# A change to a kernel

A Trainium2 kernel in raw Bass. Each change is traced through the code before it is run; then its result is given, and at the end why.

## The inputs

The reference program's inputs, by name, type and shape:

~~~text
x: float32 [2, 2048, 512]
condB_tauraws: float32 [2]
cond_256: float32 [2, 128]
condB_bn2: float32 [2]
cond_1024: float32 [2, 512]
itok_B_0_30: int32 [2]
itok_B_0_8: int32 [2]
itok_B_0_7: int32 [2]
L0_cond_tau_ctx: float32 []
L0_cond_Wg: float32 [512, 1024]
L0_cond_bg: float32 [512]
L0_cond_Wn1: float32 [128, 512]
L0_cond_bn1: float32 [128]
L0_cond_Wsoma: float32 [512, 512]
L0_cond_bsoma: float32 [512]
L0_cond_Wtemp: float32 [512, 512]
L0_cond_btemp: float32 [512]
L0_cond_Wout: float32 [512, 512]
L0_cond_gamma: float32 [512]
L0_cond_beta: float32 [512]
L1_cond_W: float32 [32, 512, 512]
L1_cond_b: float32 [32, 512]
L2_cond_W1: float32 [10, 512, 128]
L2_cond_b1: float32 [10, 128]
L2_cond_W2: float32 [10, 128, 512]
L2_cond_b2: float32 [10, 512]
L2_cond_gamma: float32 [10, 512]
L2_cond_beta: float32 [10, 512]
L3_cond_weight: float32 [8, 512, 512]
L3_cond_bias: float32 [8, 512]
~~~

## The kernel

This version passes the check below. Parts that the changes do not touch are left out, as marked.

~~~python
from contextlib import ExitStack
import concourse.bass as bass
from concourse import mybir
P = 128
BLK = 512
ALU = mybir.AluOpType
ACT = mybir.ActivationFunctionType
F32 = mybir.dt.float32
F32R = mybir.dt.float32r
I32 = mybir.dt.int32
U16 = mybir.dt.uint16
EPS = 1e-5
# ... lines 13 to 15 left out
def residual_chain_kernel(nc: bass.Bass, t: dict, out: bass.AP):
    B, SEQ, E = t["x"].shape
    NC = E // P
    NBLK = B * SEQ // BLK
    PER_SEQ = SEQ // BLK
    TILES = BLK // P
    D = t["condB_tauraws"].shape[0]
    H = t["L0_cond_Wn1"].shape[0]
    A = t["L2_cond_W1"].shape[2]
    LAST = NBLK - 1
    assert NC == 4 and TILES == 4 and D == 2 and B == 2 and H == P and A == P and NBLK == 8
# ... lines 27 to 32 left out
    with ExitStack() as ctx:
        def sb(name, shape, dt=F32):
            return ctx.enter_context(nc.sbuf_tensor(name, shape, dt))
        def sem(name):
            return ctx.enter_context(nc.semaphore(name))
        wg_h, wg_l = sb("wg_h", [P, 2 * NC, E], F32R), sb("wg_l", [P, 2 * NC, E], F32R)
# ... lines 39 to 41 left out
        wn1_h, wn1_l = sb("wn1_h", [P, NC, H], F32R), sb("wn1_l", [P, NC, H], F32R)
        wn2_h, wn2_l = sb("wn2_h", [P, D], F32R), sb("wn2_l", [P, D], F32R)
        x_tok = sb("x_tok", [P, 2, E])
        x_h, x_l = sb("x_h", [P, NC, BLK], F32R), sb("x_l", [P, NC, BLK], F32R)
        x_t = sb("x_t", [P, NC, BLK])
# ... lines 47 to 62 left out
        col_bn2 = sb("col_bn2", [P, 1])
        col_two = sb("col_two", [P, 1])
        col_wn2 = sb("col_wn2", [P, D])
        blend = sb("blend", [P, D, NC])
        dblend = sb("dblend", [P, D, NC])
        w_blend = sb("w_blend", [P, D, NC])
        taus = sb("taus", [P, 1 + D])
        alpha = sb("alpha", [P, 1 + D])
        carry = sb("carry", [P, 1 + D, NC])
        keep = sb("keep", [P, 2])
        stats = sb("stats", [P, TILES, 6])
        mv = sb("mv", [P, TILES, 2])
        rstd = sb("rstd", [P, TILES])
        nbias = sb("nbias", [P, TILES])
        newton = sb("newton", [P, 3, TILES])
        const = sb("const", [P, 4, TILES])
        l2names = ["b1", "lb1", "b2", "gamma2", "beta2", "b1b2", "beta_b2"]
        seq = {n: sb("seq_" + n, [P, B, NC]) for n in l2names}
        idx = sb("idx", [1, 8], I32)
        pt = [ctx.enter_context(nc.psum_tensor(f"pt{i}", [P, 512], F32)) for i in range(2)]
        pc = [ctx.enter_context(nc.psum_tensor(f"pc{i}", [P, 512], F32)) for i in range(2)]
        pm = [ctx.enter_context(nc.psum_tensor(f"pm{i}", [P, 512], F32)) for i in range(4)]
        u_bank = [pt[1], pc[0], pc[1], pt[1]]
        v_bank = [pc[0], pc[1], pt[1], pc[0]]
        s_bank = [pc[1], pt[1], pc[0], pc[1]]
        x_in = [sem(f"x_in{s}") for s in range(2)]
        x_turned, x_spread = sem("x_turned"), sem("x_spread")
        first_in = [sem(f"first_in{s}") for s in range(2)]
        mod_out, mod_in = sem("mod_out"), sem("mod_in")
        xt_out, n_out = sem("xt_out"), sem("n_out")
        small_in, wide_in = sem("small_in"), sem("wide_in")
        weight_in = [sem(f"weight_in{n}") for n in range(6)]
        idx_in = sem("idx_in")
        l1_in = [[sem(f"l1_in{b}{half}") for half in range(2)] for b in range(B)]
        l2_in, l3_in = ([sem(f"{n}{b}") for b in range(B)] for n in ("l2_in", "l3_in"))
        lw_in, b3_in = sem("lw_in"), sem("b3_in")
        yn_in, yx_in = sem("yn_in"), sem("yx_in")
        out_done = [sem(f"out_done{s}") for s in range(2)]
        setup_done, setup_v = sem("setup_done"), sem("setup_v")
        consts_v, consts_a = sem("consts_v"), sem("consts_a")
# ... lines 103 to 110 stand in the diff
                             "blended", "temp_lo", "ln_stats", "ln_mv"))
        ctx_carry, tr_carry, pool_step, ln_rstd = (
            sem(n) for n in ("ctx_carry", "tr_carry", "pool_step", "ln_rstd"))
        (ty_done, l1_mm, tn_done, w1_mm, xx_mm, l3_mm) = (
            sem(n) for n in ("ty_done", "l1_mm", "tn_done", "w1_mm", "xx_mm", "l3_mm"))
        (y_hi, x2_hi, x2_all, relu_done, hid_hi, n2_act, n2_dve, x3_hi) = (
            sem(n) for n in ("y_hi", "x2_hi", "x2_all", "relu_done", "hid_hi", "n2_act", "n2_dve", "x3_hi"))
        (y_sum, y_lo, x2_lo, hid_lo, ln2_stats, ln2_mv, x3_sum, x3_lo, out_ready) = (
            sem(n) for n in ("y_sum", "y_lo", "x2_lo", "hid_lo", "ln2_stats", "ln2_mv", "x3_sum", "x3_lo",
                             "out_ready"))
        ln2_rstd, stats_seen = sem("ln2_rstd"), sem("stats_seen")
        l1_hi, l1_lo, l2_hi, l2_lo, l3_hi, l3_lo = (
            sem(n) for n in ("l1_hi", "l1_lo", "l2_hi", "l2_lo", "l3_hi", "l3_lo"))
        l1_eye, l3_eye, l3_turned, bias_done = (sem(n) for n in ("l1_eye", "l3_eye", "l3_turned", "bias_done"))
        def l1_w(b):
            return (wg_h[:, 0:NC, :], wg_l[:, 0:NC, :]) if b == 0 else (wo_h[:, :, :], wo_l[:, :, :])
        def w1_w(b):
            if b == 0:
                return wn1_h[:, :, :], wn1_l[:, :, :]
            return tuple(w[:, 1, :].rearrange("p (k a) -> p k a", k=NC) for w in (ws_h, ws_l))
        def w2_w(b):
            return ws_h[:, 2 * b, :], ws_l[:, 2 * b, :]
        def l3_w(b):
            return (wg_h[:, NC:2 * NC, :], wg_l[:, NC:2 * NC, :]) if b == 0 else (wt_h[:, :, :], wt_l[:, :, :])
        l1_raw = [x_t, stage_b]
        l2_raw = [mod[:, :, :], stage_b[:, 0:2, :]]
        l3_raw = stage_b[:, :, :]
        def adapter_parts(b):
            return [(l2_raw[b][:, 0, :].rearrange("p (k a) -> p k a", k=NC),) + w1_w(b),
                    (l2_raw[b][:, 1, :],) + w2_w(b)]
        def n_tile(i, k):
            return (x_planes if isinstance(i, int) and i == 1 else x_pairs)[:, k, :]
        def x2_parts_of(i):
            return (t_h, t_l) if isinstance(i, int) and i == 0 else (s_h, s_l)
        pairs16 = x_pairs[:, :, :].rearrange("p k q -> p (k q)").bitcast(U16).rearrange("p (g q) -> p g q", q=BLK)
        planes16 = x_planes[:, :, :].rearrange("p k q -> p (k q)").bitcast(U16).rearrange(
            "p (c w q) -> p c w q", w=2, q=BLK)
        words16 = x_t[:, :, :].rearrange("p k q -> p (k q)").bitcast(U16).rearrange("p (c q w) -> p c q w", w=2, q=BLK)
        block = ctx.enter_context(nc.Block())
        def tile_of(tiles, i, j):
# ... lines 151 to 161 left out
        WN1, WGC, WGX, WSOMA, WTEMP, WOUT = range(6)
        W_COUNT = [1, 4, 4, 4, 4, 4]
        W_SCALE = [1.0, 1.0, 1.0, 1.0, 1.0, 0.5]
        W_BEFORE = [sum(W_COUNT[:n]) for n in range(6)]
        BEHIND_U = [[(WGX, [0])], [(WGX, [1, 2])], [(WGX, [3])], []]
        BEHIND_V = [[(WSOMA, [0, 1])], [(WSOMA, [2, 3])], [(WTEMP, [0, 1])], [(WTEMP, [2, 3])]]
        def w_dest(n, k):
            if n == WN1:
                return (w[:, :, :].rearrange("p a b -> p (a b)") for w in (wn1_h, wn1_l))
            h, lo, at = [None, (wg_h, wg_l, NC), (wg_h, wg_l, 0), (ws_h, ws_l, 0), (wt_h, wt_l, 0),
# ... lines 172 to 177 left out
        def n2_bank(j, c):
            return [pc[0], pc[1], pt[1], pt[0]][c] if last_block(j) else pt[c % 2]
        def l3_bank(j, k):
            if isinstance(j, int) and j == NBLK - 2:
                return [pm[0], pm[1], pt[1], pt[0]][k]
            return [pm[0], pm[1], pm[2], pm[3] if last_block(j) else pt[0]][k]
# ... lines 184 to 186 left out
        def _(sp):
            def load_weight(n):
                _, src, raw = L0W[n]
                if n == WTEMP:
                    sp.wait_ge(w_turned, W_BEFORE[WGC] + 4)
                if n == WOUT:
                    sp.wait_ge(w_turned, W_BEFORE[WTEMP] + 4)
                sp.dma_start(raw[:, :, :], src).then_inc(weight_in[n], 16)
# ... lines 195 to 200 left out
            def spread_x(i):
                sp.wait_ge(x_turned, i * 16)
                after(sp, x_woven, (i - 1) * NC)
# ... lines 204 to 207 left out
            def spread_mod(i):
                sp.wait_ge(mod_t, i + 1)
# ... lines 210 to 212 left out
            def store_xt(i):
                if isinstance(i, int) and i == 0:
                    sp.wait_ge(xcopy, TILES)
                else:
                    sp.wait_ge(x_woven, i * NC)
                sp.dma_start(block_of(xt_scratch, i), x_t[:, :, :]).then_inc(xt_out, 16)
            def store_n(j):
                sp.wait_ge(ln_out, j * TILES + TILES)
# ... lines 221 to 223 left out
            load_weight(WN1)
            load_weight(WGC)
            load_weight(WGX)
            load_weight(WSOMA)
            with nc.allow_non_contiguous_dma(reason="bias columns, a few hundred words"):
                sp.dma_start(col_bn1[:, :], t["L0_cond_bn1"].rearrange("(p k) -> p k", k=1)).then_inc(small_in, 16)
                for n, src in (("bsoma", "L0_cond_bsoma"), ("bg", "L0_cond_bg"), ("btemp", "L0_cond_btemp"),
                               ("gamma", "L0_cond_gamma"), ("beta", "L0_cond_beta")):
                    sp.dma_start(cols[n][:, :], t[src].rearrange("(k p) -> p k", p=P)).then_inc(small_in, 16)
# ... lines 233 to 250 left out
            which = [sp.value_load(idx[0:1, n:n + 1], min_val=0, max_val=m)
                     for n, m in enumerate([31, 31, 9, 9, 7, 7])]
# ... lines 253 to 258 left out
            def cols_of(src, n):
                return src[bass.ds(n, 1), :].rearrange("a (k p) -> p (a k)", p=P)
            def load_l1_half(b, half):
                src = t["L1_cond_W"][bass.ds(cat(b), 1)].rearrange("a (k p) o -> p (a k) o", p=P)
                part = slice(2 * half, 2 * half + 2)
                sp.dma_start(l1_raw[b][:, part, :], src[:, part, :]).then_inc(l1_in[b][half], 16)
# ... lines 265 to 276 left out
            def load_n_half(i, dest, half):
                part = slice(2 * half, 2 * half + 2)
                sp.dma_start(dest, block_of(n_scratch, i)[:, part, :]).then_inc(yn_in, 16)
            def load_xt_half(i, half):
                part = slice(2 * half, 2 * half + 2)
# ... lines 282 to 294 left out
            with nc.allow_non_contiguous_dma(reason="bias columns, a few hundred words"):
                for b in range(B):
                    sp.dma_start(seq["b1"][:, b, :], cols_of(t["L1_cond_b"], cat(b))).then_inc(lw_in, 16)
                    sp.dma_start(seq["lb1"][:, b, 0:1], cols_of(t["L2_cond_b1"], lang(b))).then_inc(lw_in, 16)
                    for n, src in (("b2", "L2_cond_b2"), ("gamma2", "L2_cond_gamma"), ("beta2", "L2_cond_beta")):
                        sp.dma_start(seq[n][:, b, :], cols_of(t[src], lang(b))).then_inc(lw_in, 16)
# ... lines 301 to 316 left out
            sp.wait_ge(temp_hi, NBLK * NC)
# ... lines 318 to 353 left out
        def _(pool):
# ... lines 355 to 363 left out
            for n, src in enumerate(("itok_B_0_30", "itok_B_0_8", "itok_B_0_7")):
                pool.dma_start(idx[0:1, 2 * n:2 * n + 2], t[src].rearrange("(a k) -> a k", a=1)).then_inc(idx_in, 16)
# ... lines 366 to 369 left out
            def norm_scale(at, j, have_mv, done, between=None):
# ... lines 371 to 380 left out
                if between:
                    between()
# ... lines 383 to 388 left out
                nc.gpsimd.tensor_tensor(nbias[:, :], q, nbias[:, :], ALU.mult).then_inc(done, 1)
                pool.wait_ge(pool_step, at + 8)
                pool.wait_ge(done, j + 1)
            def norm1_scale(j, between=None):
                norm_scale(j * 8 + 5, j, ln_mv, ln_rstd, between)
# ... lines 394 to 422 left out
            def add_eye(chunks, first, eye):
                for q, chunk in enumerate(chunks):
                    o = slice((first + q) * P, (first + q + 1) * P)
# ... lines 426 to 439 left out
            def adapter_lo(b):
                for n, (raw, wh, wl) in enumerate(adapter_parts(b)):
# ... lines 442 to 450 left out
            l3_residual(1)
            with pool.Fori(1, PER_SEQ) as j:
                norm2_scale(j)
            adapter_lo(1)
            with pool.Fori(PER_SEQ, NBLK) as j:
                norm2_scale(j)
        @block.tensor
        def _(pe):
            def product(acc, pairs, start=True, stop=True):
                n = len(pairs)
                for q, (ah, al, bh, bl) in enumerate(pairs):
                    nc.tensor.matmul(acc, ah, bh, start=start and q == 0, stop=False)
                    nc.tensor.matmul(acc, ah, bl, start=False, stop=False)
                    last = nc.tensor.matmul(acc, al, bh, start=False, stop=stop and q == n - 1)
                return last
            def turn(acc, sources, stop=True):
                for q, src in enumerate(sources):
                    last = nc.tensor.matmul(acc[:, q * P:(q + 1) * P], src, ident[:, :], is_transpose=True,
                                            start=(q == 0), stop=stop and (q == 3), skip_group_check=True)
                return last
            def out_cols(m):
                return slice(m * P, (m + 1) * P)
            def prepare(n, chunks):
                pe.wait_ge(weight_in[n], 16)
                raw = L0W[n][2]
                for k in chunks:
                    c = W_BEFORE[n] + k
                    if c >= 4:
                        pe.wait_ge(w_hi, c - 3)
                        pe.wait_ge(w_lo, c - 3)
                    pieces = ([raw[:, 0, out_cols(q)] for q in range(4)] if n == WN1 else
                              [raw[:, q, out_cols(k)] for q in range(4)])
                    turn(pm[c % 4], pieces).then_inc(w_turned, 1)
            def prepare_behind(lists, m):
                for n, chunks in lists[m]:
                    prepare(n, chunks)
            def ready(n):
                pe.wait_ge(w_hi, W_BEFORE[n] + W_COUNT[n])
                pe.wait_ge(w_lo, W_BEFORE[n] + W_COUNT[n])
            def turn_x(k):
# ... lines 491 to 508 stand in the diff
                if m == 1:
                    after(pe, soma_g, i * NC - 1)
                if m == 2:
                    after(pe, soma_g, i * NC)
                if m == 3:
                    pe.wait_ge(ctx_scan, i * NC + 1)
                product(u_bank[m][:, :], of_x(wg_h, wg_l, NC, out_cols(m))).then_inc(u_mm, 1)
            def mod_product(i):
                pe.wait_ge(h1_hi, i + 1)
                pe.wait_ge(h1_lo, i + 1)
                product(pt[0][0:D, :], [(wn2_h[:, :], wn2_l[:, :], h_h[:, :], h_l[:, :])]).then_inc(mod_mm, 1)
            def v_chunk(i, m):
                if m < 3:
                    pe.wait_ge(ctx_scan, i * NC + (m + 2))
                else:
                    pe.wait_ge(z_sum, i * NC + 1)
                product(v_bank[m][:, :], of_x(wg_h, wg_l, 0, out_cols(m))).then_inc(v_mm, 1)
            def soma_chunk(i, m):
                if m < 3:
                    pe.wait_ge(z_sum, i * NC + (m + 2))
                else:
                    pe.wait_ge(soma_g, i * NC + 1)
                product(s_bank[m][:, :], of_x(ws_h, ws_l, 0, out_cols(m))).then_inc(soma_mm, 1)
            def temp_product(j, chunks):
                for c in chunks:
                    pe.wait_ge(temp_hi, j * NC + (c + 1))
                    pe.wait_ge(temp_lo, j * NC + (c + 1))
                    for m in range(NC):
                        if c == 0:
                            after(pe, ln_out, j * TILES + (m - 3))
                        o = out_cols(m)
                        nc.tensor.matmul(pm[m][:, :], wt_h[:, c, o], t_h[:, c, :], start=(c == 0), stop=False)
                        nc.tensor.matmul(pm[m][:, :], wt_h[:, c, o], t_l[:, c, :], start=False, stop=False)
                        last = nc.tensor.matmul(pm[m][:, :], wt_l[:, c, o], t_h[:, c, :], start=False,
                                                stop=(c == NC - 1))
                        if c == NC - 1:
                            last.then_inc(wt_mm, 1)
            def out_product(j, k):
                if k == 0:
                    pe.wait_ge(gate_t, j * NC + NC)
                    pe.wait_ge(s_hi, j * NC + NC)
                    pe.wait_ge(s_lo, j * NC + NC)
                tok = out_cols(k)
                product(pm[k][:, :], [(s_h[:, c, tok], s_l[:, c, tok], wo_h[:, c, :], wo_l[:, c, :])
                                      for c in range(NC)]).then_inc(wo_mm, 1)
            def step_end(i, first=False):
                for m in range(NC):
                    v_chunk(i, m)
                if first:
                    ready(WOUT)
                for k in range(TILES):
                    out_product(i - 1, k)
                for m in range(NC):
                    soma_chunk(i, m)
            def step(i):
                temp_product(i - 1, range(NC))
                h1_product(i)
                u_chunk(i, 0)
                u_chunk(i, 1)
                mod_product(i)
                u_chunk(i, 2)
                u_chunk(i, 3)
                step_end(i)
            pe.wait_ge(setup_done, 1)
# ... lines 573 to 583 stand in the diff
                    mod_product(0)
            ready(WGX)
            for m in range(NC):
                v_chunk(0, m)
                prepare_behind(BEHIND_V, m)
            ready(WSOMA)
            for m in range(NC):
                soma_chunk(0, m)
            ready(WTEMP)
            temp_product(0, (0, 1))
            h1_product(1)
            u_chunk(1, 0)
            u_chunk(1, 1)
            temp_product(0, (2, 3))
            mod_product(1)
            u_chunk(1, 2)
            u_chunk(1, 3)
            pe.wait_ge(gate_t, NC)
            prepare(WOUT, range(NC))
            step_end(1, first=True)
            with pe.Fori(2, NBLK) as i:
                step(i)
            def turn_l3(b, k, bank):
                pe.wait_ge(l3_eye, (b + 1) * NC)
                if k >= 2:
                    pe.wait_ge(l3_hi, b * NC + k - 1)
                    pe.wait_ge(l3_lo, b * NC + k - 1)
                turn(bank, [l3_raw[:, q, out_cols(k)] for q in range(4)]).then_inc(l3_turned, 1)
            def turn_y(i, c, shared=False):
                if c == 0:
                    pe.wait_ge(yn_in, i * 32 + 32)
                if c < 2 and shared:
                    pe.wait_ge(x3_sum, i * NC + (c - 5))
                if c >= 2:
                    pe.wait_ge(y_sum, i * NC + (c - 1))
                turn(pt[c % 2], [n_tile(i, k)[:, out_cols(c)] for k in range(TILES)]).then_inc(ty_done, 1)
            def l1_product(i, b, m, between=None):
                if m == 0:
                    pe.wait_ge(y_hi, i * NC + NC)
                    pe.wait_ge(y_lo, i * NC + NC)
                    after(pe, relu_done, i)
# ... lines 625 to 627 left out
                o = out_cols(m)
                wh, wl = l1_w(b)
                pairs = of_x(wh, wl, 0, o)
                product(pc[m % 2][:, :], pairs[:2], stop=False)
                if between:
                    between()
                product(pc[m % 2][:, :], pairs[2:], start=False).then_inc(l1_mm, 1)
            def w1_product(i, b):
# ... lines 636 to 642 left out
                pairs = [(wh[:, c, :], wl[:, c, :], c_h[:, c, :], c_l[:, c, :]) for c in range(NC)]
                product(pc[0][:, :], pairs[:3], stop=False)
                pe.wait_ge(x2_hi, i * NC + NC)
                pe.wait_ge(x2_lo, i * NC + NC)
                product(pc[0][:, :], pairs[3:], start=False).then_inc(w1_mm, 1)
            def xx_product(i, b, k):
# ... lines 649 to 653 left out
                tok = out_cols(k)
                turn(pm[k], [x_t[:, c, tok] for c in range(NC)], stop=False)
                wh, wl = w2_w(b)
                nc.tensor.matmul(pm[k][:, :], h_h[:, tok], wh, start=False, stop=False, skip_group_check=True)
                nc.tensor.matmul(pm[k][:, :], h_l[:, tok], wh, start=False, stop=False, skip_group_check=True)
                nc.tensor.matmul(pm[k][:, :], h_h[:, tok], wl, start=False, stop=True,
                                 skip_group_check=True).then_inc(xx_mm, 1)
            def turn_n2(j, chunks):
                for c in chunks:
# ... lines 663 to 671 left out
                    turn(n2_bank(j, c), [stage_a[:, k, out_cols(c)] for k in range(TILES)]).then_inc(tn_done, 1)
# ... lines 673 to 679 left out
            def l3_tile(bank, b, k):
                tok = out_cols(k)
                wh, wl = l3_w(b)
                product(bank[:, :], [(t_h[:, c, tok], t_l[:, c, tok], wh[:, c, :], wl[:, c, :])
                                     for c in range(NC)]).then_inc(l3_mm, 1)
            def step2(i, b, bp, weights=False):
# ... lines 686 to 697 left out
                if weights:
                    pe.wait_ge(y_sum, i * NC + 2 * NC)
                    turn_l3(1, 0, pt[1])
# ... lines 701 to 703 left out
                if weights:
                    turn_l3(1, 2, pt[1])
                    turn_l3(1, 3, pc[1])
                l3_product(i - 1, bp, 3)
            def last_step2(i, b):
# ... lines 709 to 722 left out
                for c in range(NC):
                    pe.wait_ge(x3_hi, i * NC + c + 1)
                    pe.wait_ge(x3_lo, i * NC + c + 1)
                    for k in range(TILES):
                        tok, bank = out_cols(k), l3_bank(i, k)
                        nc.tensor.matmul(bank[:, :], t_h[:, c, tok], wh[:, c, :], start=(c == 0), stop=False)
                        nc.tensor.matmul(bank[:, :], t_h[:, c, tok], wl[:, c, :], start=False, stop=False)
                        last = nc.tensor.matmul(bank[:, :], t_l[:, c, tok], wh[:, c, :], start=False,
                                                stop=(c == NC - 1))
                        if c == NC - 1:
                            last.then_inc(l3_mm, 1)
            pe.wait_ge(mod_raw, NBLK)
            turn_y(0, 0)
            pe.wait_ge(soma_g, NBLK * NC - 2)
# ... lines 737 to 743 left out
            pe.wait_ge(soma_g, NBLK * NC)
            l1_product(0, 0, 0)
            l1_product(0, 0, 1)
            turn_l3(0, 0, pt[0])
            turn_l3(0, 1, pt[1])
            out_product(LAST, 0)
            out_product(LAST, 1)
            turn_l3(0, 2, pt[0])
            turn_l3(0, 3, pt[1])
# ... lines 753 to 755 left out
            l1_product(0, 0, 3)
            pe.wait_ge(l3_hi, NC)
            pe.wait_ge(l3_lo, NC)
            turn_y(1, 0)
            turn_y(1, 1)
            w1_product(0, 0)
            turn_y(1, 2)
            turn_y(1, 3)
            pe.wait_ge(ln_out, NBLK * TILES)
            for k in range(TILES):
                xx_product(0, 0, k)
            step2(1, 0, 0, weights=True)
            pe.wait_ge(l3_hi, 2 * NC)
            pe.wait_ge(l3_lo, 2 * NC)
            with pe.Fori(2, PER_SEQ) as i:
                step2(i, 0, 0)
            pe.wait_ge(l1_hi, 2 * NC)
            pe.wait_ge(l1_lo, 2 * NC)
            step2(PER_SEQ, 1, 0)
            with pe.Fori(PER_SEQ + 1, LAST) as i:
                step2(i, 1, 1)
            last_step2(LAST, 1)
        @block.scalar
        def _(act):
            def prepare(n, chunks):
                for k in chunks:
                    c = W_BEFORE[n] + k
                    hi, _ = w_dest(n, k)
                    act.wait_ge(w_turned, c + 1)
                    nc.scalar.activation(hi, pm[c % 4][:, :], ACT.Identity, scale=W_SCALE[n]).then_inc(w_hi, 1)
            def prepare_behind(lists, m):
                for n, chunks in lists[m]:
                    prepare(n, chunks)
            def weave_x(i, c):
                act.wait_ge(x_spread, i * 64)
                act.wait_ge(xt_out, i * 16)
                act.wait_ge(gated, i * NC + (c + 1 - NC))
                nc.scalar.activation(words16[:, c, :, :], planes16[:, c, :, :].rearrange("p w q -> p q w"),
                                     ACT.Identity).then_inc(x_woven, 1)
            def x_hi_part(i, c):
                act.wait_ge(x_woven, i * NC + (c + 1 - NC))
# ... lines 797 to 808 stand in the diff
                after(act, mod_out, i * 16)
                nc.scalar.activation(h1[:, :], pt[0][:, :], ACT.Gelu, bias=col_bn1[:, 0:1]).then_inc(h1_gelu, 1)
                act.wait_ge(h1_gelu, i + 1)
                after(act, mod_mm, i)
                nc.scalar.activation(h_h[:, :], h1[:, :], ACT.Identity).then_inc(h1_hi, 1)
            def gate_tanh(j, m):
                act.wait_ge(wt_mm, j * NC + (m + 1))
                after(act, s_lo, j * NC + (m - 1))
                nc.scalar.activation(gate[:, m % 2, :], pm[m][:, :], ACT.Tanh, bias=cols["btemp"][:, m:m + 1],
                                     scale=0.5).then_inc(gate_t, 1)
            def gated_soma_hi(j, m):
                after(act, wo_mm, j * TILES)
                act.wait_ge(s_prod, j * NC + (m + 1))
                nc.scalar.activation(s_h[:, m, :], gate[:, m % 2, :], ACT.Identity).then_inc(s_hi, 1)
            def gates(j, between=None):
                gate_tanh(j, 0)
                gate_tanh(j, 1)
                gated_soma_hi(j, 0)
                gate_tanh(j, 2)
                gated_soma_hi(j, 1)
                gate_tanh(j, 3)
                if between:
                    between()
                gated_soma_hi(j, 2)
                gated_soma_hi(j, 3)
            def soma_gelu(i, m):
                act.wait_ge(soma_mm, i * NC + (m + 1))
                after(act, s_prod, i * NC + (m - 3))
                nc.scalar.activation(soma[:, m, :], s_bank[m][:, :], ACT.Gelu,
                                     bias=cols["bsoma"][:, m:m + 1]).then_inc(soma_g, 1)
            def mod_tanh(i):
                act.wait_ge(mod_mm, i + 1)
                nc.scalar.activation(h1[0:D, :], pt[0][0:D, :], ACT.Tanh, bias=col_bn2[0:D, 0:1],
                                     scale=0.5).then_inc(mod_raw, 1)
                act.wait_ge(mod_raw, i + 1)
                nc.scalar.activation(h1[0:D, :], h1[0:D, :], ACT.Identity, bias=col_two[0:D, 0:1]).then_inc(mod_t, 1)
            def z_tanh(i, m):
                act.wait_ge(z_sum, i * NC + (m + 1))
                nc.scalar.activation(ctx_t[:, m, :], ctx_t[:, m, :], ACT.Tanh, bias=cols["bg"][:, m:m + 1],
                                     scale=0.5).then_inc(z_t, 1)
            def temporal_hi(i, m):
                after(act, wt_mm, i * NC)
                act.wait_ge(blended, i * NC + (m + 1))
                nc.scalar.activation(t_h[:, m, :], tr0[:, m % 2, :], ACT.Identity).then_inc(temp_hi, 1)
            def normalise1(j, k):
                if k == 0:
                    act.wait_ge(ln_rstd, j + 1)
                    after(act, n_out, j * 16)
                nc.scalar.activation(stage_a[:, k, :], pm[k][:, :], ACT.Identity, bias=nbias[:, k:k + 1],
                                     scale=rstd[:, k:k + 1]).then_inc(ln_out, 1)
            def traces_part(i, last=False):
                z_tanh(i, 0)
                if not last:
                    weave_x(i + 1, 0)
                z_tanh(i, 1)
                z_tanh(i, 2)
                if not last:
                    weave_x(i + 1, 1)
                temporal_hi(i, 0)
                z_tanh(i, 3)
                if not last:
                    weave_x(i + 1, 2)
                temporal_hi(i, 1)
                soma_gelu(i, 0)
                if not last:
                    weave_x(i + 1, 3)
                soma_gelu(i, 1)
                temporal_hi(i, 2)
                for k in range(TILES):
                    normalise1(i - 1, k)
                soma_gelu(i, 2)
                soma_gelu(i, 3)
                temporal_hi(i, 3)
                if not last:
                    for c in range(NC):
                        x_hi_part(i + 1, c)
            def step(i, last=False):
                gates(i - 1, lambda: hidden(i))
# ... lines 887 to 894 stand in the diff
            nc.scalar.activation(w_blend[:, :, :], dblend[:, :, :], ACT.Tanh, scale=0.5).then_inc(consts_a, 1)
            hidden(0)
            prepare_behind(BEHIND_U, 0)
            mod_tanh(0)
            prepare_behind(BEHIND_U, 1)
            prepare_behind(BEHIND_U, 2)
            for m in range(NC):
                z_tanh(0, m)
                prepare_behind(BEHIND_V, m)
            soma_gelu(0, 0)
            weave_x(1, 0)
            weave_x(1, 1)
            soma_gelu(0, 1)
            temporal_hi(0, 0)
            weave_x(1, 2)
            weave_x(1, 3)
            soma_gelu(0, 2)
            soma_gelu(0, 3)
            temporal_hi(0, 1)
            for c in range(NC):
                x_hi_part(1, c)
            hidden(1)
            temporal_hi(0, 2)
            temporal_hi(0, 3)
            gates(0, lambda: mod_tanh(1))
            prepare(WOUT, range(NC))
            traces_part(1)
            with act.Fori(2, LAST) as i:
                step(i)
            step(LAST, last=True)
            def linear_hi(b, chunks):
                for k in chunks:
                    act.wait_ge(l1_eye, b * NC + k + 1)
                    nc.scalar.activation(l1_w(b)[0][:, k, :], l1_raw[b][:, k, :], ACT.Identity).then_inc(l1_hi, 1)
            def adapter_hi(b):
                act.wait_ge(l2_in[b], 32)
                for raw, wh, _ in adapter_parts(b):
                    nc.scalar.activation(wh, raw, ACT.Identity).then_inc(l2_hi, 1)
            def subject_hi(b, k, bank):
                act.wait_ge(l3_turned, b * NC + k + 1)
                nc.scalar.activation(l3_w(b)[0][:, k, :], bank[:, :], ACT.Identity).then_inc(l3_hi, 1)
            def y_hi_part(i, c):
# ... lines 937 to 939 left out
                nc.scalar.activation(x_h[:, c, :], ctx_t[:, c, :], ACT.Identity,
                                     bias=cols["beta"][:, c:c + 1]).then_inc(y_hi, 1)
            def x2_parts(i, b, m):
                act.wait_ge(l1_mm, i * NC + (m + 1))
                after(act, w1_mm, i)
                nc.scalar.activation(x2_parts_of(i)[0][:, m, :], pc[m % 2][:, :], ACT.Identity, bias=seq["b1"][:, b, m:m + 1])
                after(act, xx_mm, i * TILES)
                after(act, x2_all, i * NC + (m - 3))
                nc.scalar.activation(x_t[:, m, :], pc[m % 2][:, :], ACT.Identity,
                                     bias=seq["b1b2"][:, b, m:m + 1]).then_inc(x2_hi, 1)
            def x2_beta(i, b, m):
                after(act, x3_sum, i * NC + (m - 3))
                act.wait_ge(x2_hi, i * NC + (m + 1))
                nc.scalar.activation(soma[:, m, :], x_t[:, m, :], ACT.Identity,
                                     bias=seq["beta_b2"][:, b, m:m + 1]).then_inc(x2_all, 1)
            def x3_hi_part(j, m):
                after(act, l3_mm, j * TILES)
                act.wait_ge(x3_sum, j * NC + (m + 1))
                nc.scalar.activation(t_h[:, m, :], gate[:, m % 2, :], ACT.Identity).then_inc(x3_hi, 1)
            def relu_part(i, b):
# ... lines 960 to 964 left out
                nc.scalar.activation(h_h[:, :], h1[:, :], ACT.Identity).then_inc(hid_hi, 1)
            def normalise(i, k):
                act.wait_ge(ln2_rstd, i + 1)
                after(act, tn_done, i * NC)
                nc.scalar.activation(stage_a[:, k, :], pm[k][:, :], ACT.Identity, bias=nbias[:, k:k + 1],
                                     scale=rstd[:, k:k + 1]).then_inc(n2_act, 1)
            def step2(i, b, nxt, weights=False, adapter=False):
# ... lines 972 to 993 left out
                if weights:
                    for k in range(NC):
                        subject_hi(1, k, (pt if k % 2 == 0 else pc)[1])
# ... lines 997 to 1009 left out
            subject_hi(0, 0, pt[0])
            subject_hi(0, 1, pt[1])
            adapter_hi(0)
            subject_hi(0, 2, pt[0])
            subject_hi(0, 3, pt[1])
            x2_parts(0, 0, 2)
            normalise1(LAST, 0)
            normalise1(LAST, 1)
            x2_parts(0, 0, 3)
            normalise1(LAST, 2)
            normalise1(LAST, 3)
            relu_part(0, 0)
            for c in range(NC):
                y_hi_part(1, c)
            act.wait_ge(ty_done, 2 * NC)
            for m in range(NC):
                x2_beta(0, 0, m)
            linear_hi(1, range(NC))
            act.wait_ge(n_out, 16 * NBLK)
            normalise(0, 0)
            normalise(0, 1)
            step2(1, 0, True, weights=True)
            with act.Fori(2, PER_SEQ) as i:
                step2(i, 0, True)
            step2(PER_SEQ, 1, True, adapter=True)
            with act.Fori(PER_SEQ + 1, LAST) as i:
                step2(i, 1, True)
            step2(LAST, 1, False)
            for m in range(NC):
                x3_hi_part(LAST, m)
        @block.vector
        def _(dve):
            def f32(ap):
                return ap.bitcast(F32)
            def prepare(n, chunks):
                for k in chunks:
                    c = W_BEFORE[n] + k
                    hi, lo = w_dest(n, k)
                    dve.wait_ge(w_hi, c + 1)
                    nc.vector.scalar_tensor_tensor(lo, pm[c % 4][:, :], W_SCALE[n], f32(hi), ALU.mult,
                                                   ALU.subtract).then_inc(w_lo, 1)
            def prepare_behind(lists, m):
                for n, chunks in lists[m]:
# ... lines 1053 to 1060 stand in the diff
                nc.vector.tensor_tensor(x_l[:, c, :], x_t[:, c, :], f32(x_h[:, c, :]), ALU.subtract).then_inc(xlo, 1)
            def scan_context(i, c):
                dve.wait_ge(u_mm, i * NC + (c + 1))
                if c == 0:
                    after(dve, ctx_carry, i)
                nc.vector.tensor_tensor_scan(ctx_t[:, c, :], alpha[:, 0:1].to_broadcast([P, BLK]), u_bank[c][:, :],
                                             carry[:, 0, c:c + 1], ALU.mult, ALU.add).then_inc(ctx_scan, 1)
            def hidden_lo(i):
                dve.wait_ge(h1_hi, i + 1)
                after(dve, mod_mm, i)
                nc.vector.tensor_tensor(h_l[:, :], h1[:, :], f32(h_h[:, :]), ALU.subtract).then_inc(h1_lo, 1)
            def gate_soma(j, m):
                dve.wait_ge(gate_t, j * NC + (m + 1))
                dve.wait_ge(soma_g, j * NC + (m + 1))
                nc.vector.scalar_tensor_tensor(gate[:, m % 2, :], gate[:, m % 2, :], 1.0, soma[:, m, :],
                                               ALU.add, ALU.mult).then_inc(s_prod, 1)
            def gated_soma_lo(j, m):
                after(dve, wo_mm, j * TILES)
                dve.wait_ge(s_hi, j * NC + (m + 1))
                nc.vector.tensor_tensor(s_l[:, m, :], gate[:, m % 2, :], f32(s_h[:, m, :]),
                                        ALU.subtract).then_inc(s_lo, 1)
            def gates(j, between=None):
                gate_soma(j, 0)
                gate_soma(j, 1)
                gated_soma_lo(j, 0)
                gate_soma(j, 2)
                gated_soma_lo(j, 1)
                gate_soma(j, 3)
                if between:
                    between()
                gated_soma_lo(j, 2)
                gated_soma_lo(j, 3)
            def gate_sum(i, m):
                if m == 0:
                    dve.wait_ge(ctx_carry, i + 1)
                dve.wait_ge(ctx_scan, i * NC + (m + 1))
                dve.wait_ge(v_mm, i * NC + (m + 1))
                nc.vector.tensor_tensor(ctx_t[:, m, :], v_bank[m][:, :], ctx_t[:, m, :], ALU.add).then_inc(z_sum, 1)
            def gate_x(i, m):
                dve.wait_ge(z_t, i * NC + (m + 1))
                nc.vector.scalar_tensor_tensor(ctx_t[:, m, :], ctx_t[:, m, :], 1.0, x_t[:, m, :],
                                               ALU.add, ALU.mult).then_inc(gated, 1)
            def modulate(i, m):
# ... lines 1104 to 1107 left out
                for d, tr in enumerate((tr0, tr1)):
                    nc.vector.scalar_tensor_tensor(tr[:, m % 2, :], mod[:, d, :], w_blend[:, d, m:m + 1],
                                                   ctx_t[:, m, :], ALU.mult, ALU.mult).then_inc(prods, 1)
            def scan_traces(i, m):
                for d, tr in enumerate((tr0, tr1)):
# ... lines 1113 to 1121 left out
            def temporal_lo(i, m):
                after(dve, wt_mm, i * NC)
                dve.wait_ge(temp_hi, i * NC + (m + 1))
# ... lines 1125 to 1132 left out
            def traces_part(i, last=False):
# ... lines 1134 to 1161 left out
                if not last:
                    for c in range(NC):
                        x_lo_chunk(i + 1, c)
            def step(i, last=False):
# ... lines 1166 to 1168 left out
                traces_part(i, last)
# ... lines 1170 to 1176 left out
            prepare(WN1, [0])
            prepare(WGC, range(NC))
# ... lines 1179 to 1234 left out
            prepare(WOUT, range(NC))
# ... lines 1236 to 1238 left out
            step(LAST, last=True)
# ... lines 1240 to 1249 left out
            def y_sum_part(i, c):
# ... lines 1251 to 1253 left out
                nc.vector.scalar_tensor_tensor(ctx_t[:, c, :], pt[c % 2][:, :], cols["gamma"][:, c:c + 1],
                                               ctx_t[:, c, :], ALU.mult, ALU.add).then_inc(y_sum, 1)
            def y_lo_part(i, c):
                dve.wait_ge(y_hi, i * NC + (c + 1))
                nc.vector.scalar_tensor_tensor(x_l[:, c, :], ctx_t[:, c, :], cols["beta"][:, c:c + 1],
                                               f32(x_h[:, c, :]), ALU.add, ALU.subtract).then_inc(y_lo, 1)
# ... lines 1260 to 1298 left out
            def step2(i, b, bp, weights=False):
                last = last_block(i)
# ... lines 1301 to 1312 left out
                if not last:
# ... lines 1314 to 1319 left out
                if not last:
                    y_sum_part(i + 1, 2)
                output(i - 1, bp, 1)
                if not last:
# ... lines 1324 to 1327 left out
                if weights:
                    subject_lo(1, 0, pt[1])
# ... lines 1330 to 1332 left out
                if weights:
                    subject_lo(1, 2, pt[1])
                    subject_lo(1, 3, pc[1])
                if last:
# ... lines 1337 to 1341 left out
                if last:
# ... lines 1343 to 1355 left out
            subject_lo(0, 0, pt[0])
            subject_lo(0, 1, pt[1])
            for n, (raw, wh, wl) in enumerate(adapter_parts(0)):
# ... lines 1359 to 1362 left out
            subject_lo(0, 2, pt[0])
            subject_lo(0, 3, pt[1])
# ... lines 1365 to 1421 left out
~~~

## The check

Each version is built for the chip and then run in the instruction-level simulator with its race detector on. The run must end, and the outputs must be finite and agree with the reference within bounds. A version can fail by a data race, a semaphore race, a deadlock, NaN or inf, wrong values, a read of memory that it has not written, or a refusal by the build. The simulator fills memory that was never written with NaN and refuses most reads of bytes that still belong to an earlier tile.

## Change 1, to the kernel above

~~~diff
--- before.py
+++ after.py
@@ -103,8 +103,8 @@
         w_turned, w_hi, w_lo = sem("w_turned"), sem("w_hi"), sem("w_lo")
         tx_done, h1_mm, u_mm, v_mm, mod_mm, soma_mm, wt_mm, wo_mm = (
             sem(n) for n in ("tx_done", "h1_mm", "u_mm", "v_mm", "mod_mm", "soma_mm", "wt_mm", "wo_mm"))
-        x_woven, xcopy, h1_gelu, h1_hi, soma_g, mod_raw, mod_t, z_t, temp_hi, gate_t, s_hi, ln_out = (
-            sem(n) for n in ("x_woven", "xcopy", "h1_gelu", "h1_hi", "soma_g", "mod_raw", "mod_t", "z_t", "temp_hi",
+        x_high, x_woven, xcopy, h1_gelu, h1_hi, soma_g, mod_raw, mod_t, z_t, temp_hi, gate_t, s_hi, ln_out = (
+            sem(n) for n in ("x_high", "x_woven", "xcopy", "h1_gelu", "h1_hi", "soma_g", "mod_raw", "mod_t", "z_t", "temp_hi",
                              "gate_t", "s_hi", "ln_out"))
         xlo, ctx_scan, z_sum, h1_lo, s_prod, s_lo, gated, prods, traces, blended, temp_lo, ln_stats, ln_mv = (
             sem(n) for n in ("xlo", "ctx_scan", "z_sum", "h1_lo", "s_prod", "s_lo", "gated", "prods", "traces",
@@ -491,18 +491,37 @@
                 pe.wait_ge(x_in[k] if k < 2 else first_in[k - 2], 16)
                 if k >= 2:
                     pe.wait_ge(xcopy, k - 1)
+                    pe.wait_ge(xlo, k - 1)
                 turn(pt[k % 2], [x_first(k)[:, out_cols(c)] for c in range(NC)]).then_inc(tx_done, 1)
             def of_x(wh, wl, at, o):
                 return [(wh[:, at + c, o], wl[:, at + c, o], x_h[:, c, :], x_l[:, c, :]) for c in range(NC)]
-            def h1_product(i, between=None):
+            def first_products():
+                pairs = of_x(wn1_h, wn1_l, 0, slice(0, H))
+                pe.wait_ge(x_high, TILES)
+                pe.wait_ge(xlo, TILES - 1)
+                pe.wait_ge(w_hi, 1)
+                for q, (ah, al, bh, bl) in enumerate(pairs):
+                    nc.tensor.matmul(pt[0][:, :], ah, bh, start=(q == 0), stop=False)
+                pe.wait_ge(xlo, TILES)
+                for ah, al, bh, bl in pairs:
+                    nc.tensor.matmul(pt[0][:, :], ah, bl, start=False, stop=False)
+                prepare(WGC, range(NC))
+                pe.wait_ge(w_lo, 1)
+                for q, (ah, al, bh, bl) in enumerate(pairs):
+                    last = nc.tensor.matmul(pt[0][:, :], al, bh, start=False, stop=(q == NC - 1))
+                last.then_inc(h1_mm, 1)
+                pe.wait_ge(xcopy, TILES)
+                for q, pair in enumerate(of_x(wg_h, wg_l, NC, out_cols(0))):
+                    pe.wait_ge(w_hi, W_BEFORE[WGC] + q + 1)
+                    pe.wait_ge(w_lo, W_BEFORE[WGC] + q + 1)
+                    last = product(u_bank[0][:, :], [pair], start=(q == 0), stop=(q == NC - 1))
+                last.then_inc(u_mm, 1)
+            def h1_product(i):
                 pe.wait_ge(xcopy, i * TILES + TILES)
                 pe.wait_ge(xlo, i * TILES + TILES)
                 after(pe, mod_raw, i)
                 pairs = of_x(wn1_h, wn1_l, 0, slice(0, H))
-                product(pt[0][:, :], pairs[:2], stop=False)
-                if between:
-                    between()
-                product(pt[0][:, :], pairs[2:], start=False).then_inc(h1_mm, 1)
+                product(pt[0][:, :], pairs).then_inc(h1_mm, 1)
             def u_chunk(i, m):
                 if m == 0:
                     after(pe, soma_g, i * NC - 2)
@@ -573,11 +592,10 @@
             for k in range(TILES):
                 turn_x(k)
             prepare(WN1, [0])
-            ready(WN1)
-            h1_product(0, lambda: prepare(WGC, range(NC)))
-            ready(WGC)
+            first_products()
             for m in range(NC):
-                u_chunk(0, m)
+                if m > 0:
+                    u_chunk(0, m)
                 prepare_behind(BEHIND_U, m)
                 if m == 1:
                     pe.wait_ge(consts_v, 2)
@@ -797,12 +815,11 @@
                 if c == 0:
                     act.wait_ge(soma_mm, i * NC)
                 nc.scalar.activation(x_h[:, c, :], x_t[:, c, :], ACT.Identity).then_inc(xcopy, 1)
-            def copy_x(k):
+            def first_x(k, dest, done):
                 tok = slice(k * P, (k + 1) * P)
                 act.wait_ge(tx_done, k + 1)
                 src = pt[k % 2][:, :].rearrange("p (c q) -> p c q", c=NC)
-                nc.scalar.activation(x_h[:, :, tok], src, ACT.Identity)
-                nc.scalar.activation(x_t[:, :, tok], src, ACT.Identity).then_inc(xcopy, 1)
+                nc.scalar.activation(dest[:, :, tok], src, ACT.Identity).then_inc(done, 1)
             def hidden(i):
                 act.wait_ge(h1_mm, i + 1)
                 after(act, h1_lo, i)
@@ -887,8 +904,10 @@
                 mod_tanh(i)
                 traces_part(i, last)
             for k in range(TILES):
-                copy_x(k)
-            prepare(WN1, [0])
+                first_x(k, x_h, x_high)
+                if k == TILES - 1:
+                    prepare(WN1, [0])
+                first_x(k, x_t, xcopy)
             prepare(WGC, range(NC))
             act.wait_ge(consts_v, 1)
             nc.scalar.activation(alpha[:, :], taus[:, :], ACT.Tanh, scale=-0.5).then_inc(consts_a, 1)
@@ -1053,8 +1072,9 @@
                     prepare(n, chunks)
             def x_lo_part(k):
                 tok = slice(k * P, (k + 1) * P)
-                dve.wait_ge(xcopy, k + 1)
-                nc.vector.tensor_tensor(x_l[:, :, tok], x_t[:, :, tok], f32(x_h[:, :, tok]),
+                dve.wait_ge(x_high, k + 1)
+                src = pt[k % 2][:, :].rearrange("p (c q) -> p c q", c=NC)
+                nc.vector.tensor_tensor(x_l[:, :, tok], src, f32(x_h[:, :, tok]),
                                         ALU.subtract).then_inc(xlo, 1)
             def x_lo_chunk(i, c):
                 dve.wait_ge(xcopy, i * NC + (c + 1))
~~~

### Trace

1. The hunks, in order.
- Hunk 1 adds the semaphore `x_high`.
- Hunk 2 touches PE. `turn_x` also waits on `xlo` for k >= 2. `first_products` replaces `h1_product(0, ...)` and `u_chunk(0, 0)`, using pt[0], pt[1] and pm[0..3] with `x_high`, `xlo`, `xcopy`, `w_hi` and `w_lo`. `h1_product` loses `between`.
- Hunk 3 calls `first_products()`, drops both `ready` calls and starts `u_chunk` at m = 1.
- Hunk 4 replaces `copy_x` on ACT with `first_x(k, dest, done)`.
- Hunk 5 issues x_h with `x_high`, then x_t with `xcopy`. For k = 3 the WN1 hi copy stands between them.
- Hunk 6 makes DVE's `x_lo_part` wait on `x_high` and read pt[k%2] instead of x_t.

2. Names and counts. `x_high` has one incrementer, `first_x(k, x_h, x_high)`, and reaches 4. `xcopy` still gains 4 in block 0, so `i * NC + ...` in `x_lo_chunk` and `h1_product(1)` (8) keep their meaning. `xlo` also still reaches 4. `h1_mm` and `u_mm` get one increment each from `first_products`, and the loop from m = 1 adds three to `u_mm`, for a total of 4. `scan_context(0, c)` waits for 1..4. The names unpack in equal number: 13 targets and 13 strings. One extra semaphore is small beside the 256 on the core, of which some are reserved.

3. Is pt[k%2] rewritten before both readers finish? The readers of pt[0] for k = 0 are ACT x_h, ACT x_t and DVE x_l. `turn_x(2)` waits `xcopy >= 1` (x_t(0), with x_h(0) earlier on the FIFO ACT engine) and `xlo >= 1`. `turn_x(3)` waits for 2 and 2, covering k = 1 on pt[1]. The added line `pe.wait_ge(xlo, k - 1)` is exactly what the moved DVE read requires.

4. `first_products` overwrites pt[0], last filled by k = 2. DVE's read is covered by `xlo >= TILES - 1` = 3. ACT's x_t(2) read has no direct wait; `x_high >= 4` is waited for. ACT order is x_h(2), x_t(2), x_h(3), so the fourth `x_high` comes from an instruction behind x_t(2). The PSUM page says the ScalarE queue is strict FIFO, and the old `copy_x` used the same form, an unmarked x_h write followed by the counted x_t. The read is therefore finished before the overwrite.

5. Operands of the three groups in pt[0]. ah*bh reads wn1_h and all of x_h, with `w_hi >= 1` and `x_high >= 4`. ah*bl reads x_l after `xlo >= 4`. al*bh reads wn1_l after `w_lo >= 1`. start is set only on the first matmul and stop only on the last al matmul, so 12 products accumulate, the same set as before in another order. The transposes between them go to pm banks, and has_written bits are cleared per bank, so pt[0]'s sums survive.

6. Slots for `prepare(WGC, range(NC))`: c = 1, 2, 3 take pm[1..3]. c = 4 takes pm[0] after `w_hi >= 1` and `w_lo >= 1`. WN1 used pm[0], and both of its readers are covered.

7. The first u chunk goes to pt[1], last filled by k = 3. Its readers are x_h(3), covered by `x_high` 4, x_t(3), covered by `xcopy >= TILES`, and DVE x_l(3), covered by the earlier `xlo >= 4`. Pair q reads wg_h[:, 4+q, 0:128]. Chunk k is built from `raw[:, q, out_cols(k)]`, so it is the k-th contraction block and c = 1 + k. Its wait is `w_hi` and `w_lo` >= 1 + q + 1 = 2, 3, 4, 5, which matches chunk q. At the end both stand at 5, so `u_chunk(0, 1..3)` need no `ready(WGC)`. pc[0] and pc[1] have no earlier use here. m = 3 returns to pt[1] behind `ctx_scan >= 1`, the scan that read chunk 0.

8. Could the start cycle? ACT issues x_h(3), then waits `w_turned >= 1`, then x_t(3). PE reaches WN1's turn after `turn_x(3)`, which needs only `xcopy` 2 and `xlo` 2. So `w_turned` 1 arrives, ACT moves on, and `xcopy` reaches 4. PE needs `xcopy` 4 only after the WGC turns. Turn c = 4 needs `w_lo` 1, and DVE gives it after `w_hi` 1.

9. Where DVE calls `x_lo_part` is left out. In the passing code PE needed `xlo` 4 before any WGC turn, while DVE's printed `prepare(WN1, [0])` and `prepare(WGC, ...)` are adjacent. The x_lo calls must therefore stand before them. `x_lo_part(0)` now needs only `x_high` 1, which ACT gives after waiting only for `tx_done` 1. Any hidden wait in front of them is not visible, but nothing printed closes a cycle.

10. Who reads x_t, now that its last copy is later? `store_xt(0)` waits `xcopy >= TILES`. `gate_x(0, m)` waits `z_t`, produced by ACT after x_t(3). Block 0's x_l no longer depends on x_t.

11. Operand legality and values. DVE's tensor_tensor has one PSUM input and one SBUF input; the rule forbids only a second PSUM tensor. The view `p (c q) -> p c q` is [128, 4, 128], as are x_l and x_h over `tok`. The fp32 transpose is copied unchanged into x_t, so pt minus x_h equals the old difference.

12. Can two engines be in one bank at once? After x_h(k), `x_high` releases DVE's read of pt[k%2] while ACT continues straight to x_t(k), reading the same bank. Nothing orders these two reads. The PSUM page says read against read on one bank and quadrant also raises PSUM_COLLISION on silicon. For k = 3, WN1's hi copy stands between, but for k = 0, 1, 2 they overlap. The check is the simulator with a race detector. Two reads change no bytes, so this is a fault only if the detector also counts reads as a bank conflict, which the printed material does not settle. It remains the open risk.

13. Remaining places: `hidden(0)` reads pt[0] after `h1_mm` 1, and `mod_product(0)` rewrites it behind `h1_hi`. `h1_product(1)` waits on `mod_raw`. The removed `between` had only the one caller, now gone.

14. Weighing. Counts, banks, weights and order all close. The riskiest new access is DVE's read of pt[k%2]; against PE it is closed by `pe.wait_ge(xlo, k - 1)` and the `xlo` waits in `first_products`. Against ACT it is an unordered pair of reads, harmless to the values in simulation. The forecast is a pass, with a bank conflict between those two reads as the main alternative.

Verdict before the run: it passes the check (chance of passing: 72 in 100).

### Result

The version failed with a data race.

~~~text
PsumBankConflict: PSUM bank conflict (core 0): DVE READ(pt0) and the earlier Activation READ(pt0) both use PSUM bank 0, partitions 0-31, and nothing orders them: the earlier instruction is Activation instruction #2 and engine DVE is only synchronized with Activation instructions through #1.
Prior Instruction I-3231 : ACT Activation wait:S[tx_done]>=1 out=[dt.float32@x_t_set:[[2048, 128], [512, 4], [1, 128]]] in=[dt.float32@pt0_set:[[512, 128], [1, 512]], 0, 1, 0] func=ActivationFunctionType.Identity  update:S[xcopy]++1
Current Instruction I-4226 : DVE TensorTensor wait:S[x_high]>=1 out=[dt.float32r@x_l_set:[[2048, 128], [512, 4], [1, 128]]] in=[dt.float32@pt0_set:[[512, 128], [1, 512]], dt.float32@x_h_set:[[2048, 128], [512, 4], [1, 128]]] op=AluOpType.subtract  update:S[xlo]++1
~~~

## Trying a fix

Step 12 already found this fault. The prior instruction, Activation #2, is `first_x(0, x_t, xcopy)`; DVE's subtraction waits only for `x_high` >= 1, so it is synchronized through #1, the x_h copy. Before each x_t copy, ACT must wait for `xlo` k + 1.

~~~diff
--- before.py
+++ after.py
@@ -908,4 +908,5 @@
                 if k == TILES - 1:
                     prepare(WN1, [0])
+                act.wait_ge(xlo, k + 1)
                 first_x(k, x_t, xcopy)
             prepare(WGC, range(NC))
~~~

Each bank is now read in the order x_h, x_l, x_t, and `xlo` k + 1 covers exactly subtraction k. The early x_h products remain ahead of x_t(3). The new risk is a cycle, since ACT now waits on DVE: subtraction k needs only `x_high` k + 1, already issued. The left-out DVE lines before it likely hold no wait on later ACT work, because `turn_x(2)` already needed `xlo` 1. A hidden second conflict is the remaining doubt. Chance of passing: 88 in 100.

The patched version passed the check.

The pass confirms that `act.wait_ge(xlo, k + 1)` orders all four pairs and closes no cycle; the patched version was not run on a chip. The patch cures the fault and keeps the early x_h products. It gives up the overlap of each x_t copy with its subtraction, and makes `pe.wait_ge(xlo, k - 1)` redundant. The try's "must" is too strong: a DVE wait for `xcopy` k + 1 before the subtraction would order the pair too, but would put the last subtraction behind x_t(3). The forecast guessed at left-out DVE lines; `turn_x(2)` could not rule out a wait there on x_t(0).

## Why change 1 failed

The PSUM page of the Trainium skill gives the rule: two engines must be ordered on one bank and quadrant, reads against reads included. Before the change, `dve.wait_ge(xcopy, k + 1)` and the read of `x_t[:, :, tok]` kept DVE off PSUM there. A chip would be harmed where the reads overlap: the page measured ScalarE-read with VectorE-read raising `PSUM_COLLISION`, with colliding readers mostly getting wrong data.

The trace in hindsight. Step 12 found the exact pair and cited the page, then left it as an open risk: "Two reads change no bytes, so this is a fault only if the detector also counts reads as a bank conflict". The "only if" is false: by the page that the step cites, the unordered reads are a fault on a chip whatever the detector counts, and colliding readers can get wrong data although memory stays unchanged. That pointed to a failure.

Step 12 also treats k = 3 as apart because WN1's hi copy "stands between". That copy only delays x_t(3) on ACT; no wait orders it with DVE, so all four k lacked order. The failing run stopped at k = 0 and did not reach the others.

Step 14 repeats the error with "harmless to the values in simulation", which answers neither the bank check nor the chip. Its "Counts, banks, weights and order all close" is false too, since the two reads of each bank were unordered.

The pass of the patched version shows no second fault behind the first.

To carry over. When a change moves an operand's read from SBUF to a PSUM bank, list every other engine's access to that bank in the same quadrants, reads included, and see that waits order each pair with the new read, directly or through a chain. A wait on the first of two ACT reads does not cover the second.
